# A change to a kernel

A Trainium2 kernel in raw Bass. Each change is traced through the code before it is run; then its result is given, and at the end why.

## The inputs

From the reference program:

~~~python
kernel_name = 'mk_sandwich_d1_jaxref_r8_205f3d'
~~~

The reference program's inputs, by name, type and shape:

~~~text
L0_attn_x: float32 [2, 1024, 128]
L0_attn_Wq: float32 [128, 128]
L0_attn_Wk: float32 [128, 128]
L0_attn_Wv: float32 [128, 256]
L0_attn_Wg: float32 [128, 256]
L0_attn_Wgk1: float32 [128, 16]
L0_attn_Wgk2: float32 [16, 128]
L0_attn_bgk2: float32 [128]
L0_attn_Wo: float32 [256, 128]
L0_attn_rms_w: float32 [64]
L0_ffn_wqkv: float32 [2, 128, 1536]
L0_ffn_q_scale: float32 [2, 64]
L0_ffn_k_scale: float32 [2, 64]
L0_ffn_wo: float32 [2, 512, 128]
L0_ffn_ln_g: float32 [2, 128]
L0_ffn_ln_b: float32 [2, 128]
L0_ffn_w1: float32 [2, 128, 682]
L0_ffn_b1: float32 [2, 682]
L0_ffn_w2: float32 [2, 341, 128]
L0_ffn_b2: float32 [2, 128]
~~~

## The kernel

This version passes the check below. Parts that the changes do not touch are left out, as marked.

~~~python
from contextlib import ExitStack
import concourse.bass as bass
from concourse import mybir
F32 = mybir.dt.float32
BF16 = mybir.dt.bfloat16
U32 = mybir.dt.uint32
ALU = mybir.AluOpType
ACT = mybir.ActivationFunctionType
AX = mybir.AxisListType
P = 128
EPS = 1e-5
LN2 = 0.6931471805599453
def wait(engine, semaphore, count):
    if isinstance(count, int) and count <= 0:
        return
    engine.wait_ge(semaphore, count)
def build_program(nc, x, Wq, Wk, Wv, Wg, Wgk1, Wgk2, bgk2, Wo, rms_w,
# ... lines 18 to 21 left out
    NT = B * TILES_PER_BATCH
# ... lines 23 to 28 left out
    DEPTH, _, QKV = wqkv.shape
# ... lines 30 to 34 left out
    HID = w2.shape[1]
    NJ = (HID + P - 1) // P
    ROWS = [min(P, HID - j * P) for j in range(NJ)]
    GROUP = 4
    assert B == 2 and D == P and 2 * CH == P and 2 * W == P
    ctx = ExitStack()
    with ctx:
        def sb(name, cols, dt=F32):
            return ctx.enter_context(nc.sbuf_tensor(name, [P, cols], dt))
# ... lines 44 to 57 left out
        scales = sb("scales", DEPTH * 2 * DH)
        wqk_sb = sb("wqk_sb", 2 * P)
        wvg_sb = sb("wvg_sb", 2 * GV)
        wgk1_sb = sb("wgk1_sb", RANK)
        wgk1_t = sb("wgk1_t", P)
# ... lines 63 to 71 stand in the diff
        wqkv_sb = sb("wqkv_sb", DEPTH * QKV)
        wo_sb = sb("wo_sb", DEPTH * PAIRS * D)
        w1_sb = sb("w1_sb", DEPTH * 2 * HID)
        w2_sb = sb("w2_sb", DEPTH * NJ * D)
        def b1_col(l, half, j):
            at = B1_AT + (l * 2 + half) * NJ + j
# ... lines 78 to 81 left out
        stream = [(ping, pong)[l % 2] for l in range(DEPTH + 1)]
# ... lines 83 to 86 left out
        hid = sb("hid", 2 * NJ * GROUP * P)
        gelu = sb("gelu", 2 * GROUP * P)
        PW, VW = B * P, B * GV
        a_t, v_sb = hid[:, 0:2 * VW], hid[:, NJ * GROUP * P:NJ * GROUP * P + 2 * VW]
# ... lines 91 to 139 left out
        mv_z = sb("mv_z", 2)
        ln_z = sb("ln_z", 1)
        rstd_z = sb("rstd_z", 1)
        zn = sb("zn", 2 * P)
        st_o = sb("st_o", NT * 6)
        mv_o = sb("mv_o", NT * 2)
        ln_o = sb("ln_o", NT)
        rstd_o = sb("rstd_o", NT)
        shift_o = sb("shift_o", NT)
        ON_ACT = 6
        xo, res = x_in, stream[DEPTH - 1]
        d = sems("d_ident d_const d_masks d_x0 d_x1 d_x2 d_low d_qk d_vg d_out_w d_gcols d_rms d_qkv d_cols d_scales d_tab d_ffn d_half d_out")
        s = sems(
# ... lines 153 to 157 left out
            "osq_ready oss_ready oln_ready or_ready og1_ready og2_ready ogt_done ogt_ready y_done y_stats y_aggr "
            "y_ln y_rstd yn_ready x1_ready f_stats f_aggr f_ln f_rstd xf_ready "
# ... lines 160 to 166 stand in the diff
            at = (n % B) * (T + 1) + (n // B) * P
            return h_t[:, at:at + P]
        block = ctx.enter_context(nc.Block())
        def iterate(engine, step, first=-2, end=NT + 2, before={}):
            for k in range(first, end):
                if k in before:
                    before[k]()
                step(k, k % 2)
        def staged(fn, k, parity, lag, *args):
# ... lines 176 to 178 left out
            fn(n, (parity + lag) % 2, *args)
        def paired(fn, k, lag):
            if 0 <= k + lag < NP:
                fn(k + lag, (k + lag) % 2)
# ... lines 183 to 189 left out
        def both(first, lo, hi):
            return psum[:, first * 512:(first + 2) * 512].rearrange("p (i x) -> p i x", i=2)[:, :, lo:hi]
# ... lines 192 to 198 stand in the diff
            return min(count, most) if isinstance(count, int) else count
        @block.sync
        def _(sp):
# ... lines 202 to 220 left out
            for l in range(DEPTH):
# ... lines 222 to 226 left out
            sp.dma_start(wqkv_sb[:, :].rearrange("p (l n) -> p l n", l=DEPTH),
                         wqkv.rearrange("l k n -> k l n")).then_inc(d["d_qkv"], 16)
            sp.dma_start(wo_sb[:, :].rearrange("p (l c n) -> p l c n", l=DEPTH, c=PAIRS),
                         wo.rearrange("l (c p) n -> p l c n", p=P)).then_inc(d["d_qkv"], 16)
            sp.dma_start(w1_sb[:, :].rearrange("p (l n) -> p l n", l=DEPTH),
                         w1.rearrange("l k n -> k l n")).then_inc(d["d_ffn"], 16)
            w2v = w2_sb[:, :].rearrange("p (l c n) -> p l c n", l=DEPTH, c=NJ)
            for l in range(DEPTH):
                sp.dma_start(w2v[:, l, 0:NJ - 1, :],
                             w2[l, 0:(NJ - 1) * P, :].rearrange("(c p) n -> p c n", p=P)).then_inc(d["d_ffn"], 16)
                sp.dma_start(w2v[0:ROWS[-1], l, NJ - 1, :], w2[l, (NJ - 1) * P:HID, :]).then_inc(d["d_ffn"], 16)
                sp.dma_start(w2v[ROWS[-1]:ROWS[-1] + 1, l, NJ - 1, :], b2[l:l + 1, :]).then_inc(d["d_ffn"], 16)
            with nc.allow_non_contiguous_dma(reason="per-partition columns of the small vectors"):
                sp.dma_start(columns[:, 4:4 + DEPTH], ln_g.rearrange("l p -> p l")).then_inc(d["d_cols"], 16)
                sp.dma_start(columns[:, 4 + DEPTH:4 + 2 * DEPTH],
                               ln_b.rearrange("l p -> p l")).then_inc(d["d_cols"], 16)
                for l in range(DEPTH):
                    for half in range(2):
                        at = B1_AT + (l * 2 + half) * NJ
                        sp.dma_start(columns[:, at:at + NJ - 1],
                                       b1[l, half * HID:half * HID + (NJ - 1) * P].rearrange("(j p) -> p j", p=P)
                                       ).then_inc(d["d_cols"], 16)
                        sp.dma_start(columns[0:ROWS[-1], at + NJ - 1:at + NJ],
                                       b1[l, half * HID + (NJ - 1) * P:(half + 1) * HID].rearrange("(p a) -> p a", a=1)
                                       ).then_inc(d["d_cols"], 16)
            for l in range(DEPTH):
                for n in range(NT):
                    N = NT * l + n
                    at = (n % 4) * D
                    sp.wait_ge(s["mid_ready"], N + 1)
                    wait(sp, s["zn_ready"], N - 3)
# ... lines 258 to 264 left out
            for g in range(NG - 1):
                sp.wait_ge(s["res_ready"], g + 1)
                for b in range(B):
                    t0 = g * GROUP // B
                    sp.dma_start(out[b, t0 * P:(t0 + GROUP // B) * P, :].rearrange("(t p) d -> p t d", p=P),
                                 ov[:, g * GROUP + b:(g + 1) * GROUP:B, :]).then_inc(d["d_out"], 16)
# ... lines 271 to 275 left out
            sp.wait_ge(d["d_out"], 16 * (B * (NG - 1) + 2))
        @block.gpsimd
        def _(pool):
# ... lines 279 to 298 left out
            def first_cos_table():
                pool.wait_ge(d["d_tab"], 2 * 16)
                pool.wait_ge(d["d_scales"], 2 * DEPTH * 16)
# ... lines 302 to 316 left out
            def decayed(o, u, par, c):
                pool.tensor_tensor(o.rearrange("p (b v) -> p b v", b=B), u[:, :].rearrange("p (b v) -> p b v", b=B),
                                   dlast[:, par * 2 * B + c:(par + 1) * 2 * B:2].unsqueeze(2).to_broadcast([P, B, GDV]),
                                   ALU.mult).then_inc(s[("s1_ready", "s0_ready")[c]], 1)
# ... lines 321 to 331 left out
            def gate_values(t, par):
# ... lines 333 to 335 left out
                pool.tensor_tensor(gate[:, c], gate_in[:, c], gate_sig[:, :], ALU.mult).then_inc(s["gate_ready"], 1)
            def gate_o(t, par):
# ... lines 338 to 341 left out
                pool.tensor_tensor(og2[:, c], og1[:, :], gate[:, c], ALU.mult).then_inc(s["og2_ready"], 1)
            def add_y(t, par):
                wait(pool, s["yn_ready"], t + 1)
                pool.tensor_tensor(pair_of(x_attn, t), pair_of(x_in, t), yn[:, par * PW:(par + 1) * PW], ALU.add
                                   ).then_inc(s["x1_ready"], 1)
            def normalise_f(t, par):
                wait(pool, s["f_rstd"], t + 1)
                for b in range(B):
                    at = par * B + b
                    ins = pool.tensor_scalar(tile_of(stream[0], t * B + b), tile_of(x_attn, t * B + b),
                                             mv_f[:, 2 * at:2 * at + 1], rstd_f[:, at:at + 1], ALU.subtract, ALU.mult)
# ... lines 353 to 363 left out
            iterate(pool, gla_step, first=-3, end=NP, before={4: first_cos_table, 6: lambda: sin_table(0)})
            normalise_f(NP - 2, NP % 2)
            for l in range(DEPTH):
                base = NT * l
                def rotate_add(n, par):
                    N = base + n
                    wait(pool, s["rot_ready"], N + 1)
                    wait(pool, s["qkt_done"], N - 1)
                    wait(pool, s["vup_ready"], base + max(n - 1, 0))
                    a, b, o = (t.rearrange("p (h e r) -> p h e r", e=2, r=DH // 2) for t in
                               (rot1[:, :], rot2[:, :], qr[:, par * 2 * INNER:(par + 1) * 2 * INNER]))
                    pool.tensor_tensor(o, a, b[:, :, ::-1, :], ALU.add).then_inc(s["add_ready"], 1)
                def scale_qk(n, par):
# ... lines 377 to 379 left out
                    wait(pool, s["vup_ready"], base + max(n - 1, 0))
                    a = qr[:, par * 2 * INNER:(par + 1) * 2 * INNER].rearrange("p (h e) -> p h e", e=DH)
                    pool.tensor_tensor(a, a, inv[:, :].unsqueeze(2).to_broadcast([P, 2 * AH, DH]), ALU.mult
                                       ).then_inc(s["qr_ready"], 1)
                def mix_values(n, par):
# ... lines 385 to 388 left out
                    pool.tensor_scalar(v_mix[0:W, (n % 4) * W_:(n % 4 + 1) * W_], v_cur[0:W, par * W_:(par + 1) * W_],
                                       1.0, 0.0, ALU.mult, ALU.add).then_inc(s["vlow_ready"], 1)
                def keep_values(n, par):
# ... lines 392 to 397 left out
                    pool.tensor_scalar(v_mix[W:P, at:at + W_], v_cur[W:P, par * W_:(par + 1) * W_], 1.0, 0.0, ALU.mult, ALU.add
                                       ).then_inc(s["vup_ready"], 1)
# ... lines 400 to 403 left out
                    staged(rotate_add, k, par, 2)
                step(-2, 0)
# ... lines 406 to 417 stand in the diff
                pool.wait_ge(s["xo_ready"], min(2 * (g + 1), ON_ACT // 2))
                wait(pool, s["xo_act_ready"], (g + 1) * GROUP - ON_ACT)
                pool.tensor_tensor(res[:, c], xo[:, c], x_attn[:, c], ALU.add).then_inc(s["res_ready"], 1)
        @block.tensor
        def _(pe):
# ... lines 423 to 531 left out
            def transpose_o(t, par):
                wait(pe, s["og2_ready"], t + 1)
                for i in range(2 * B):
                    ins = pe.transpose(bank[6 + i // 2][:, HC + i % 2 * P:HC + (i % 2 + 1) * P],
                                       og2[:, par * VW + i * P:par * VW + (i + 1) * P], ident)
                ins.then_inc(s["ogt_done"], 1)
# ... lines 538 to 563 left out
            iterate(pe, gla_step, first=-3, end=NP)
            gla_transpose_o, gla_project_out = transpose_o, project_out
# ... lines 566 to 572 stand in the diff
                    ins = mm(bank[block_banks(b)[half]][0:ROWS[j], :], w1_sb[:, at:at + ROWS[j]],
                             z_t[:, g * FB:(g + 1) * FB])
                ins.then_inc(s["h1_done"], 1)
            def hidden_products(m, g, half):
# ... lines 577 to 583 stand in the diff
                    o = bank[product_bank(g, half)][:, i * P:(i + 1) * P]
                    for j in range(NJ):
                        K = P if j < NJ - 1 else ROWS[j] + 1
                        at = ((G % 2) * NJ + j) * FB + i * P
# ... lines 588 to 603 stand in the diff
                base = NT * l
                wl = wqkv_sb[:, l * QKV:(l + 1) * QKV]
                def free_bank(n, gla, ffn, left=0):
                    if isinstance(n, int) and n == 0:
                        for name in gla if l == 0 else ():
                            pe.wait_ge(s[name], NP)
                        if l:
                            a_layer = {"hid_ready": NG * NJ, "ffn_ready": 2 * NG}[ffn]
                            pe.wait_ge(s[ffn], a_layer * l - left)
                def transpose_in(n, par):
                    N = base + n
                    free_bank(n, ("xnt_ready", "kabs_ready", "gmin_ready"), "hid_ready", NG * NJ - 4)
# ... lines 616 to 621 stand in the diff
                    wait(pe, s["z_ready"], N - 6)
                    pe.transpose(p_mix[:, 0:P], tile_of(stream[l], n), ident).then_inc(s["xtr_done"], 1)
                def project_qk(n, par):
                    N = base + n
                    wait(pe, s["ht_ready"], N + 1)
# ... lines 627 to 633 stand in the diff
                    N = base + n
                    free_bank(n, ("v_ready", "gin_ready"), "ffn_ready")
                    wait(pe, s["ht_ready"], N + 1)
                    wait(pe, s["vcur_ready"], N)
                    wait(pe, s["ot_ready"], N - 1)
                    mm(p_vo[:, :], h_cols(n), wl[:, 2 * INNER:3 * INNER]).then_inc(s["v_done"], 1)
                def transpose_qk(n, par):
                    N = base + n
                    free_bank(n, ("atm_ready", "kdtok_ready", "u1_ready"), "hid_ready")
                    wait(pe, s["qr_ready"], N + 1)
                    wait(pe, s["on_ready"], N - 1)
# ... lines 645 to 648 left out
                def scores(n, par):
# ... lines 650 to 654 left out
                    wait(pe, s["pt0_ready"], N)
                    wait(pe, s["pt1_ready"], N)
# ... lines 657 to 687 left out
                def weigh_values(n, par):
                    N = base + n
                    wait(pe, s["qkt_ready"], capped(N + 2, base + NT))
                    wait(pe, s["vcur_ready"], N + 1)
                    wait(pe, s["vlow_ready"], N + 1)
                    wait(pe, s["vup_ready"], base + max(n - 1, 0))
                    for a in range(2):
                        wait(pe, s[("pt0_ready", "pt1_ready")[a]], N + 1)
# ... lines 696 to 702 left out
                def transpose_o(n, par):
                    N = base + n
                    wait(pe, s["on_ready"], N + 1)
                    wait(pe, s["vcur_ready"], capped(N + 2, base + NT))
                    wait(pe, s["ot_ready"], N)
                    for c in range(PAIRS):
                        ins = pe.transpose(p_vo[:, c * P:(c + 1) * P], o_n[:, c * P:(c + 1) * P], ident)
                    ins.then_inc(s["ot_done"], 1)
                def project_o(n, par):
# ... lines 712 to 718 stand in the diff
                                 start=(c == 0), stop=(c == PAIRS - 1))
                    ins.then_inc(s["wo_done"], 1)
# ... lines 721 to 727 stand in the diff
                def attn_step(k, par):
                    staged(scores, k, par, 0)
# ... lines 730 to 733 left out
                    staged(project_o, k, par, -1)
                    staged(transpose_probs, k, par, 0)
# ... lines 736 to 754 stand in the diff
                        pe.wait_ge(d["d_qkv"], 32)
                        pe.wait_ge(s["yn_ready"], NP - 1)
                    transpose_in(0, 0)
                def enter_on():
# ... lines 759 to 772 stand in the diff
            act.dma_start(wqk_sb[:, P:2 * P], Wk).then_inc(d["d_qk"], 16)
            act.dma_start(wvg_sb[:, 0:GV], Wv).then_inc(d["d_vg"], 16)
            act.dma_start(wvg_sb[:, GV:2 * GV], Wg).then_inc(d["d_vg"], 16)
            act.preload_act_table_set("natural_log_exp_and_others")
# ... lines 777 to 855 left out
            def copy_o_t(t, par):
                wait(act, s["ogt_done"], t + 1)
                wait(act, s["y_done"], t - 1)
                act.activation(og_t[:, par * VW:(par + 1) * VW].rearrange("p (i x) -> p i x", i=2), both(6, HC, 512), ACT.Copy).then_inc(s["ogt_ready"], 1)
# ... lines 860 to 881 left out
            def gla_step(k, par):
# ... lines 883 to 887 left out
                paired(copy_o_t, k, -1)
# ... lines 889 to 902 left out
                paired(copy_xn_t, k, 2)
                paired(copy_v, k, 1)
# ... lines 905 to 922 stand in the diff
                base = NT * l
                def copy_h_t(n, par):
                    N = base + n
                    at = (n % B) * (T + 1) + (n // B) * P
                    wait(act, s["xtr_done"], N + 1)
                    if n == 0:
                        wait(act, s["v_done"], base)
                        wait(act, s["qk_done"], base)
                    act.activation(h_t[0:D // 2, at:at + P], p_mix[0:D // 2, 0:P], ACT.Copy)
                    act.activation(h_t[D // 2:P, at + 1:at + 1 + P], p_mix[D // 2:P, 0:P], ACT.Copy
                                   ).then_inc(s["ht_ready"], 1)
                def squares(n, par):
                    N = base + n
                    wait(act, s["rot_ready"], N + 1)
                    wait(act, s["ss_ready"], N)
                    act.activation(sq[:, :], p_qk[:, :], ACT.Square).then_inc(s["sq_ready"], 1)
# ... lines 939 to 959 left out
                def copy_probs_t(n, par):
                    N = base + n
                    wait(act, s["pv_done"], N)
                    for a in range(2):
                        wait(act, s[("pt0_done", "pt1_done")[a]], N + 1)
                        act.activation(probs_t[:, a * 512:(a + 1) * 512], p_sc[:, a * 512:(a + 1) * 512], ACT.Copy
                                       ).then_inc(s[("pt0_ready", "pt1_ready")[a]], 1)
                def copy_o_t(n, par):
                    N = base + n
                    wait(act, s["ot_done"], N + 1)
                    wait(act, s["wo_done"], N)
                    act.activation(o_t[:, :], p_vo[:, :], ACT.Copy).then_inc(s["ot_ready"], 1)
                def copy_v_cur(n, par):
# ... lines 973 to 976 left out
                    wait(act, s["vup_ready"], N - 1)
# ... lines 978 to 980 left out
                def ln_of_z(n, par):
                    N = base + n
                    wait(act, s["z_aggr"], N + 1)
                    act.activation(ln_z[:, :], mv_z[:, 1:2], ACT.Ln, bias=eps_col).then_inc(s["z_ln"], 1)
                def rstd_of_z(n, par):
                    N = base + n
                    wait(act, s["z_ln"], N + 1)
                    wait(act, s["zn_ready"], N)
                    act.activation(rstd_z[:, :], ln_z[:, :], ACT.Exp, scale=-0.5).then_inc(s["z_rstd"], 1)
                def copy_z_t(n, par):
                    N = base + n
                    wait(act, s["zt_done"], N + 1)
                    act.activation(z_t[:, bass.ds(n * P, P)], p_mix[:, 3 * P:4 * P], ACT.Identity,
                                   bias=lnb_col[l], scale=lng_col[l]).then_inc(s["z_ready"], 1)
                def attn_step(k, par):
                    staged(ln_of_squares, k, par, 1)
                    staged(inverse_norms, k, par, 1)
                    staged(copy_o_t, k, par, -1)
                    if k + 3 > 1:
                        staged(copy_h_t, k, par, 3)
# ... lines 1001 to 1003 left out
                    staged(rstd_of_z, k, par, -2)
                    staged(copy_qk_t, k, par, 1)
                    staged(copy_probs_t, k, par, 0)
# ... lines 1007 to 1022 stand in the diff
                act.activation(ln_o[:, n0:n1], mv_o[:, 2 * n0 + 1:2 * n1:2], ACT.Ln, bias=eps_col
                               ).then_inc(s["lno_ready"], 1)
                act.wait_ge(s["lno_ready"], i + 1)
                act.activation(rstd_o[:, n0:n1], ln_o[:, n0:n1], ACT.Exp, scale=-0.5).then_inc(s["rstdo_ready"], 1)
                if i == 0:
                    act.wait_ge(s["shifto_ready"], 1)
                    for n in range(ON_ACT, NT - GROUP):
                        act.activation(tile_of(xo, n), tile_of(stream[DEPTH], n), ACT.Identity,
                                       bias=shift_o[:, n:n + 1], scale=rstd_o[:, n:n + 1]
                                       ).then_inc(s["xo_act_ready"], 1)
        @block.vector
# ... lines 1034 to 1039 stand in the diff
            def stats(buf, st, t, par):
                for b in range(B):
# ... lines 1042 to 1058 left out
            def decay_min(t, par):
# ... lines 1060 to 1064 left out
                dve.tensor_scalar(gk_min[:, :], b_xg, bgk2_col, 0.0, ALU.add, ALU.min
                                  ).then_inc(s["gmin_ready"], 1)
            def decay_cumulate(t, par):
# ... lines 1068 to 1072 left out
                dve.tensor_tensor_scan(cum[:, :], keep, logsig[:, :], 0.0, ALU.mult, ALU.add
                                       ).then_inc(s["cum_ready"], 1)
            def decay_k(t, par):
# ... lines 1076 to 1079 left out
                dve.tensor_tensor(kd[:, par * PW:(par + 1) * PW], b_qk[:, PW:2 * PW], dec_k[:, :], ALU.mult
                                  ).then_inc(s["kd_ready"], 1)
            def decay_q(t, par):
# ... lines 1083 to 1085 left out
                dve.scalar_tensor_tensor(out=qg[:, par * PW:(par + 1) * PW], in0=b_qk[:, 0:PW], scalar=float(GDK) ** -0.5,
                                         in1=dec_q[:, :], op0=ALU.mult, op1=ALU.mult).then_inc(s["qg_ready"], 1)
# ... lines 1088 to 1095 left out
            def state_0(t, par):
# ... lines 1097 to 1102 left out
                dve.tensor_tensor(u_0[:, :], bank[5][:, HC:HC + B * GDV], state[:, at:at + B * GDV], ALU.add
                                  ).then_inc(s["u0_ready"], 1)
            def state_1(t, par):
# ... lines 1106 to 1108 left out
                dve.tensor_tensor(u_1[:, :], bank[4][:, HC:HC + B * GDV], state[:, at:at + B * GDV], ALU.add
# ... lines 1110 to 1117 left out
            def sum_o(t, par):
                wait(dve, s["osq_ready"], t + 1)
                wait(dve, s["oln_ready"], t)
                dve.tensor_reduce(o_ss[:, :], o_sq[:, :].rearrange("p (g v) -> p g v", v=GDV), AX.X, ALU.add
                                  ).then_inc(s["oss_ready"], 1)
            def scale_o(t, par):
                wait(dve, s["or_ready"], t + 1)
                wait(dve, s["og2_ready"], t)
                dve.tensor_tensor(og1[:, :].rearrange("p (g i v) -> p i g v", i=2, v=GDV),
                                  both(6, 0, HC).rearrange("p i (g v) -> p i g v", v=GDV),
                                  o_r[:, :].rearrange("p (i g) -> p i g", i=2).unsqueeze(3)
                                  .to_broadcast([P, 2, B * GH // 2, GDV]), ALU.mult).then_inc(s["og1_ready"], 1)
# ... lines 1130 to 1137 left out
            def normalise_y(t, par):
                wait(dve, s["y_rstd"], t + 1)
                wait(dve, s["x1_ready"], t - 1)
                for b in range(B):
                    at = par * B + b
                    ins = dve.tensor_scalar(yn[:, at * P:(at + 1) * P], y_cols(t)[:, b * D:(b + 1) * D], mv_y[:, 2 * at:2 * at + 1],
                                            rstd_y[:, at:at + 1], ALU.subtract, ALU.mult)
# ... lines 1145 to 1181 left out
            iterate(dve, gla_step, first=-3, end=NP, before={-2: copy_gate_weights, NP - 1: cast_consts})
            def add_ffn(m, g, half):
                G = m * NG + g
                n0 = g * GROUP + 2 * half
                dve.wait_ge(s["h2_done"], 2 * G + half + 1)
                dve.tensor_tensor(stream[m + 1][:, n0 * D:(n0 + 2) * D],
                                  bank[product_bank(g, half)][:, half * 2 * D:(half + 1) * 2 * D],
                                  middle[:, (n0 + 2) * D:(n0 + 4) * D], ALU.add).then_inc(s["ffn_ready"], 1)
                if m == DEPTH - 1:
                    dve.wait_ge(s["ffn_ready"], 2 * G + half + 1)
                    for n in (n0, n0 + 1):
                        dve.bn_stats(st_o[:, 6 * n:6 * n + 6], tile_of(stream[m + 1], n)).then_inc(s["sto_ready"], 1)
                    for n in (n0, n0 + 1):
                        dve.wait_ge(s["sto_ready"], n + 1)
                        dve.bn_aggr(mv_o[:, 2 * n:2 * n + 2], st_o[:, 6 * n:6 * n + 6]).then_inc(s["mvo_ready"], 1)
            def normalise_out(n):
                dve.wait_ge(s["rstdo_ready"], 1 if n < NT - GROUP else 2 + (n - (NT - GROUP)) // 2)
                for m in (n, n + 1):
# ... lines 1200 to 1208 stand in the diff
                            wait(dve, s["h2_done"], 2 * (m * NG + g - 1))
                        at = (((m * NG + g) % 2) * NJ + j) * FB
                        dve.scalar_tensor_tensor(out=hid[0:ROWS[j], at:at + FB],
                                                 in0=bank[block_banks(g * NJ + j)[0]][0:ROWS[j], :], scalar=b1_col(m, 0, j),
                                                 in1=gelu[0:ROWS[j], (i % 2) * FB:(i % 2 + 1) * FB],
# ... lines 1214 to 1234 stand in the diff
                base = NT * l
                def rotate(n, par):
                    N = base + n
                    if n == 0:
                        dve.wait_ge(s["table_ready"], l + 1)
                    wait(dve, s["qk_done"], N + 1)
                    wait(dve, s["add_ready"], N)
                    x = p_qk[:, :].rearrange("p (i h e) -> p i h e", i=2, e=DH)
                    for table, o in ((cos_t, rot1), (sin_t, rot2)):
                        tab = table[:, (n // B) * 2 * DH:(n // B + 1) * 2 * DH].rearrange("p (i e) -> p i e", i=2)
                        ins = dve.tensor_tensor(o[:, :].rearrange("p (i h e) -> p i h e", i=2, e=DH), x,
                                                tab.unsqueeze(2).to_broadcast([P, 2, AH, DH]), ALU.mult)
                    ins.then_inc(s["rot_ready"], 1)
                def sum_squares(n, par):
                    N = base + n
                    wait(dve, s["sq_ready"], N + 1)
                    wait(dve, s["ssc_ready"], N)
                    dve.tensor_reduce(ss[:, :], sq[:, :].rearrange("p (h e) -> p h e", e=DH), AX.X, ALU.add
                                      ).then_inc(s["ss_ready"], 1)
                def bound_squares(n, par):
                    N = base + n
                    wait(dve, s["ss_ready"], N + 1)
                    wait(dve, s["ssl_ready"], N)
                    dve.tensor_scalar(ssc[:, :], ss[:, :], 1e-24, None, ALU.max).then_inc(s["ssc_ready"], 1)
# ... lines 1259 to 1266 left out
                def subtract_max(n, par, a):
# ... lines 1268 to 1270 left out
                    dve.tensor_tensor(heads_of(probs, a, par * AH * P), heads_of(p_sc, a),
                                      neg_max[:, a * PAIRS:(a + 1) * PAIRS].unsqueeze(2).to_broadcast([P, PAIRS, P]), ALU.add
# ... lines 1273 to 1276 left out
                def row_reciprocals(n, par):
                    N = base + n
                    wait(dve, s["pv_done"], N + 1)
                    wait(dve, s["on_ready"], N)
                    dve.reciprocal(row_rec[:, :].rearrange("p (a c e) -> p a c e", a=2, e=1), weighed(DH, 1)
                                   ).then_inc(s["rec_ready"], 1)
                def normalise_o(n, par):
                    N = base + n
                    wait(dve, s["rec_ready"], N + 1)
                    wait(dve, s["ot_done"], N)
                    dve.tensor_tensor(o_n[:, :].rearrange("p (c a e) -> p a c e", a=2, e=DH), weighed(0, DH),
                                      row_rec[:, :].rearrange("p (a c) -> p a c", a=2).unsqueeze(3)
                                      .to_broadcast([P, 2, PAIRS, DH]), ALU.mult).then_inc(s["on_ready"], 1)
                def add_attention(n, par):
                    N = base + n
                    wait(dve, s["wo_done"], N + 1)
                    dve.tensor_tensor(middle[:, bass.ds((n + 2) * D, D)], p_mix[:, P:2 * P], tile_of(stream[l], n),
                                      ALU.add).then_inc(s["mid_ready"], 1)
                def stats_z(n, par):
                    N = base + n
                    wait(dve, d["d_half"], 48 * (N + 1))
                    wait(dve, s["z_aggr"], N)
                    dve.bn_stats(st_z[:, :], hcat[:, n % 4 * P:(n % 4 + 1) * P]).then_inc(s["z_stats"], 1)
                def aggregate_z(n, par):
                    N = base + n
                    wait(dve, s["z_stats"], N + 1)
                    wait(dve, s["zn_ready"], N)
                    dve.bn_aggr(mv_z[:, :], st_z[:, :]).then_inc(s["z_aggr"], 1)
                def normalise_z(n, par):
                    N = base + n
                    wait(dve, s["z_rstd"], N + 1)
                    wait(dve, s["zt_done"], N - 1)
                    dve.tensor_scalar(zn[:, par * P:(par + 1) * P], hcat[:, n % 4 * P:(n % 4 + 1) * P], mv_z[:, 0:1],
                                      rstd_z[:, :], ALU.subtract, ALU.mult).then_inc(s["zn_ready"], 1)
                def attn_step(k, par):
                    staged(row_reciprocals, k, par, -1)
                    staged(normalise_o, k, par, -1)
# ... lines 1314 to 1317 left out
                    staged(stats_z, k, par, -2)
                    staged(aggregate_z, k, par, -2)
                    staged(rotate, k, par, 2)
                    staged(normalise_z, k, par, -2)
# ... lines 1322 to 1336 stand in the diff
                c = slice(n * D, (n + 2) * D)
                dve.tensor_tensor(res[:, c], xo[:, c], x_attn[:, c], ALU.add).then_inc(s["last_res_ready"], 1)
# ... lines 1339 to 1353 left out
def rotary_tables(n, dh, window, qk_scale):
    import numpy as np
    half = np.arange(0, dh, 2, dtype=np.float32)
    freq = (np.float32(1.0) / np.power(np.float32(10000.0), half / np.float32(dh))).astype(np.float32)
# ... lines 1358 to 1360 left out
    base = ((half + np.float32(0.4 * dh)) / np.float32(1.4 * dh)).astype(np.float64)
# ... lines 1362 to 1367 left out
        both = np.stack([g * sc * qk_scale, g / sc], axis=1)
# ... lines 1369 to 1389 left out
~~~

## The check

Each version is built for the chip and then run in the instruction-level simulator with its race detector on. The run must end, and the outputs must be finite and agree with the reference within bounds. A version can fail by a data race, a semaphore race, a deadlock, NaN or inf, wrong values, a read of memory that it has not written, or a refusal by the build. The simulator fills memory that was never written with NaN and refuses most reads of bytes that still belong to an earlier tile.

## Change 1, to the kernel above

~~~diff
--- before.py
+++ after.py
@@ -63,9 +63,11 @@
         wgk2_sb = sb("wgk2_sb", P)
         wgk_sb = sb("wgk_sb", P)
         wout_sb = sb("wout_sb", 2 * D)
+        rstd_half = sb("rstd_half", 1)
         columns = sb("columns", 4 + 2 * DEPTH + DEPTH * 2 * NJ)
         bgk2_col, rms_col = columns[:, 0:1], columns[:, 1:2]
         eps_col, norm_bias_col = columns[:, 2:3], columns[:, 3:4]
+        half_power = rstd_half[:, :]
         lng_col = [columns[:, 4 + l:5 + l] for l in range(DEPTH)]
         lnb_col = [columns[:, 4 + DEPTH + l:5 + DEPTH + l] for l in range(DEPTH)]
         B1_AT = 4 + 2 * DEPTH
@@ -160,7 +162,7 @@
             "table_ready cos_ready xtr_done ht_ready qk_done rot_ready sq_ready ss_ready ssc_ready ssl_ready inv_ready "
             "add_ready qr_ready qkt_done qkt_ready v_done vcur_ready vlow_ready vup_ready sc_done max_ready sub_ready "
             "p_ready pt0_done pt1_done pt0_ready pt1_ready pv_done rec_ready on_ready ot_done ot_ready wo_done mid_ready "
-            "z_stats z_aggr z_ln z_rstd zn_ready zt_done z_ready "
+            "z_stats z_aggr z_ln z_rstd half_ready zn_ready zt_done z_ready "
             "h1_done gelu_ready hid_ready h2_done ffn_ready sto_ready mvo_ready "
             "lno_ready rstdo_ready shifto_ready xo_ready xo_act_ready res_ready last_res_ready")
         def h_cols(n):
@@ -192,7 +194,7 @@
         NG, FB = NT // GROUP, GROUP * P
         LAST = NT - 1
         def block_banks(i):
-            return ((1, 2), (6, 7), (4, 5), (0, 3))[i] if i < 4 else ((6, 7), (4, 5))[i % 2]
+            return ((1, 2), (6, 7), (4, 5), (1, 2))[i] if i < 4 else ((6, 7), (4, 5))[i % 2]
         def product_bank(g, half):
             return 7 if (g, half) == (NG - 1, 1) else 3
         def capped(count, most):
@@ -406,12 +408,21 @@
                 if l == 0:
                     add_y(NP - 1, (NP - 1) % 2)
                     normalise_f(NP - 1, (NP - 1) % 2)
+                def rstd_of_z(n):
+                    N = base + n
+                    wait(pool, s["z_ln"], N + 1)
+                    wait(pool, s["zn_ready"], N)
+                    pool.tensor_tensor(rstd_z[:, :], ln_z[:, :], half_power, ALU.pow).then_inc(s["z_rstd"], 1)
                 iterate(pool, step, first=-1, end=NT)
                 if l + 1 < DEPTH:
                     pool.wait_ge(s["rot_ready"], base + NT)
                     pool.wait_ge(s["vup_ready"], base + NT)
                     cos_table(l + 1)
                     sin_table(l + 1)
+                pool.wait_ge(s["half_ready"], 1)
+                pool.wait_ge(s["vup_ready"], base + NT)
+                for n in (NT - 2, NT - 1):
+                    rstd_of_z(n)
             pool.wait_ge(s["vup_ready"], DEPTH * NT)
             for g in range(NT // GROUP - 1):
                 c = slice(g * GROUP * D, (g + 1) * GROUP * D)
@@ -566,7 +577,9 @@
             def hidden_block(m, g, j):
                 i = (m * NG + g) * NJ + j
                 b = g * NJ + j
-                if b > 3:
+                if j == 0:
+                    pe.wait_ge(s["z_ready"], NT * m + (g + 1) * GROUP)
+                if b >= 3:
                     pe.wait_ge(s["hid_ready"], i - 1 if b > 5 else i - 2)
                 for half in (1, 0):
                     at = m * 2 * HID + half * HID + j * P
@@ -577,7 +590,7 @@
                 G = m * NG + g
                 pe.wait_ge(s["hid_ready"], (G + 1) * NJ)
                 if (g, half) == (0, 0):
-                    pe.wait_ge(s["hid_ready"], (G + 1) * NJ + 1)
+                    pe.wait_ge(s["ot_ready"], NT * (m + 1))
                 elif product_bank(g, half) == product_bank(0, 0):
                     wait(pe, s["ffn_ready"], 2 * G + half)
                 for i in (2 * half, 2 * half + 1):
@@ -588,16 +601,15 @@
                         ins = mm(o, hid[0:K, at:at + P], w2_sb[0:K, (m * NJ + j) * D:(m * NJ + j + 1) * D],
                                  start=(j == 0), stop=(j == NJ - 1))
                 ins.then_inc(s["h2_done"], 1)
-            def feed_forward(m, *first_tile):
-                pe.wait_ge(s["z_ready"], NT * (m + 1))
-                for g in range(NG):
+            def feed_forward(m, groups, beside):
+                for g in groups:
                     for j in range(NJ):
-                        if g == NG - 2 and j > 0 and first_tile:
-                            first_tile[j - 1]()
-                        if g > 0:
-                            hidden_block(m, g, j)
+                        for fn in beside.get((g, j), ()):
+                            fn()
+                        hidden_block(m, g, j)
                         if g > 0 and j > 0:
                             hidden_products(m, g - 1, j - 1)
+            def last_products(m):
                 hidden_products(m, NG - 1, 0)
                 hidden_products(m, NG - 1, 1)
             for l in range(DEPTH):
@@ -616,6 +628,8 @@
                     if l == 0:
                         pe.wait_ge(s["xf_ready"], n // B + 1)
                     elif n in (0, 2, GROUP):
+                        if n == 0:
+                            pe.wait_ge(s["z_ready"], base)
                         pe.wait_ge(s["ffn_ready"], 2 * NG * (l - 1) + {0: 1, 2: 2, GROUP: 2 * NG}[n])
                     wait(pe, s["ht_ready"], N)
                     wait(pe, s["mid_ready"], N - 4)
@@ -627,7 +641,7 @@
                     wait(pe, s["sq_ready"], N)
                     wait(pe, s["rot_ready"], N)
                     free_bank(n, ("qg_ready", "kd_ready", "v_ready", "gin_ready"), "hid_ready",
-                              NG * NJ - 1)
+                              NG * NJ - 4)
                     mm(p_qk[:, 0:INNER], h_cols(n), wl[:, 0:INNER])
                     mm(p_qk[:, INNER:2 * INNER], h_cols(n), wl[:, INNER:2 * INNER]).then_inc(s["qk_done"], 1)
                 def project_v(n, par):
@@ -712,7 +726,7 @@
                     N = base + n
                     wait(pe, s["ot_ready"], N + 1)
                     wait(pe, s["ht_ready"], capped(N + 5, base + NT))
-                    wait(pe, s["z_ready"], N - 2)
+                    wait(pe, s["z_ready"], N - 2 if n < NT - 1 else N - 1)
                     wait(pe, s["mid_ready"], N)
                     for c in range(PAIRS):
                         ins = mm(p_mix[:, P:2 * P], o_t[:, c * P:(c + 1) * P], wo_sb[:, (l * PAIRS + c) * D:(l * PAIRS + c + 1) * D],
@@ -721,7 +735,7 @@
                 def transpose_z(n, par):
                     N = base + n
                     wait(pe, s["zn_ready"], N + 1)
-                    wait(pe, s["mid_ready"], capped(N + 3, base + NT))
+                    wait(pe, s["mid_ready"], base + min(n + 3 if n < NT - 3 else n + 2, NT))
                     wait(pe, s["ht_ready"], capped(N + 7, base + NT))
                     wait(pe, s["z_ready"], N)
                     pe.transpose(p_mix[:, 3 * P:4 * P], zn[:, par * P:(par + 1) * P], ident).then_inc(s["zt_done"], 1)
@@ -736,19 +750,24 @@
                     staged(project_v, k, par, 1)
                     staged(transpose_z, k, par, -3)
                     staged(weigh_values, k, par, 0)
-                def early_blocks():
-                    if l == 0:
-                        pe.wait_ge(d["d_ffn"], 16 * 7)
-                    pe.wait_ge(s["z_ready"], base + GROUP)
-                    pe.wait_ge(s["rot_ready"], base + NT)
-                    pe.wait_ge(s["sq_ready"], base + NT)
-                    hidden_block(l, 0, 0)
-                    pe.wait_ge(s["pt0_ready"], base + NT)
-                    pe.wait_ge(s["pt1_ready"], base + NT)
-                    hidden_block(l, 0, 1)
-                def last_early_block():
-                    pe.wait_ge(s["on_ready"], base + NT)
-                    hidden_block(l, 0, 2)
+                def drain():
+                    last = NT - 1
+                    def first_block():
+                        transpose_z(last - 2, (last - 2) % 2)
+                        if l == 0:
+                            pe.wait_ge(d["d_ffn"], 16 * 7)
+                        pe.wait_ge(s["rot_ready"], base + NT)
+                        pe.wait_ge(s["sq_ready"], base + NT)
+                    def second_block():
+                        transpose_o(last, last % 2)
+                        pe.wait_ge(s["pt0_ready"], base + NT)
+                        pe.wait_ge(s["pt1_ready"], base + NT)
+                    def third_block():
+                        project_o(last, last % 2)
+                        pe.wait_ge(s["on_ready"], base + NT)
+                    feed_forward(l, (0, 1), {(0, 0): (first_block,), (0, 1): (second_block,), (0, 2): (third_block,),
+                                             (1, 0): (lambda: transpose_z(last - 1, (last - 1) % 2),),
+                                             (1, 2): (lambda: transpose_z(last, last % 2),)})
                 def enter():
                     if l == 0:
                         pe.wait_ge(s["zero_pool"], 1)
@@ -759,14 +778,17 @@
                     project_qk(0, 0)
                     transpose_in(1, 1)
                 if l:
-                    feed_forward(l - 1, enter, enter_on)
+                    feed_forward(l - 1, range(2, NG), {(NG - 2, 1): (enter,), (NG - 2, 2): (enter_on,)})
+                    last_products(l - 1)
                 else:
                     enter()
                     enter_on()
                     gla_transpose_o(NP - 1, (NP - 1) % 2)
                     gla_project_out(NP - 1, (NP - 1) % 2)
-                iterate(pe, attn_step, first=-1, end=NT + 3, before={NT: early_blocks, NT + 1: last_early_block})
-            feed_forward(DEPTH - 1)
+                iterate(pe, attn_step, first=-1, end=NT)
+                drain()
+            feed_forward(DEPTH - 1, range(2, NG), {})
+            last_products(DEPTH - 1)
         @block.scalar
         def _(act):
             act.dma_start(wqk_sb[:, 0:P], Wq).then_inc(d["d_qk"], 16)
@@ -905,18 +927,17 @@
             act.wait_ge(s["col_consts"], 2)
             iterate(act, gla_step, first=-3, end=NP, before={0: scale_out_weights})
             gla_o_t = copy_o_t
-            def feed_forward(m, *first_tile):
-                for g in range(NG):
+            def feed_forward(m, groups, beside):
+                for g in groups:
                     for j in range(NJ):
-                        if first_tile and (g, j) in ((NG - 2, 1), (NG - 1, 0), (NG - 1, 2)):
-                            first_tile[{(NG - 2, 1): 0, (NG - 1, 0): 1, (NG - 1, 2): 2}[g, j]]()
+                        for fn in beside.get((g, j), ()):
+                            fn()
                         i = (m * NG + g) * NJ + j
                         act.wait_ge(s["h1_done"], i + 1)
                         wait(act, s["hid_ready"], i - 1)
                         act.activation(gelu[0:ROWS[j], (i % 2) * FB:(i % 2 + 1) * FB],
                                        bank[block_banks(g * NJ + j)[1]][0:ROWS[j], :], ACT.Gelu, bias=b1_col(m, 1, j)
                                        ).then_inc(s["gelu_ready"], 1)
-                act.preload_act_table_set("natural_log_exp_and_others")
             act.wait_ge(s["zero_pool"], 1)
             act.wait_ge(d["d_cols"], 10 * 16)
             for l in range(DEPTH):
@@ -1007,16 +1028,27 @@
                     staged(squares, k, par, 2)
                     staged(copy_v_cur, k, par, 1)
                     staged(copy_z_t, k, par, -3)
+                def drain():
+                    last = NT - 1
+                    copy_z_t(last - 2, (last - 2) % 2)
+                    act.preload_act_table_set("gelu_and_others")
+                    feed_forward(l, (0, 1), {(0, 1): (lambda: copy_o_t(last, last % 2),),
+                                             (1, 0): (lambda: copy_z_t(last - 1, (last - 1) % 2),),
+                                             (1, 2): (lambda: copy_z_t(last, last % 2),)})
                 if l:
-                    feed_forward(l - 1, lambda: copy_h_t(0, 0), lambda: copy_h_t(1, 1), lambda: squares(0, 0))
+                    feed_forward(l - 1, range(2, NG), {(NG - 2, 1): (lambda: copy_h_t(0, 0),), (NG - 1, 0): (lambda: copy_h_t(1, 1),),
+                                                       (NG - 1, 2): (lambda: squares(0, 0),)})
+                    act.preload_act_table_set("natural_log_exp_and_others")
                 else:
                     last = NP - 1
                     for stage, n in ((copy_h_t, 0), (gla_o_t, last), (ln_of_f, last - 1), (rstd_of_f, last - 1),
                                      (copy_h_t, 1), (ln_of_y, last), (rstd_of_y, last),
                                      (squares, 0), (ln_of_f, last), (rstd_of_f, last)):
                         stage(n, n % 2)
-                iterate(act, attn_step, first=-1, end=NT + 4)
-            feed_forward(DEPTH - 1)
+                iterate(act, attn_step, first=-1, end=NT)
+                drain()
+            feed_forward(DEPTH - 1, range(2, NG), {})
+            act.preload_act_table_set("natural_log_exp_and_others")
             bounds = [0] + list(range(NT - GROUP, NT + 1, 2))
             for i, (n0, n1) in enumerate(zip(bounds, bounds[1:])):
                 act.wait_ge(s["mvo_ready"], n1)
@@ -1034,6 +1066,7 @@
         def _(dve):
             dve.memset(eps_col, EPS).then_inc(s["col_consts"], 1)
             dve.memset(norm_bias_col, 15 * LN2).then_inc(s["col_consts"], 1)
+            dve.memset(half_power, -0.5).then_inc(s["half_ready"], 1)
             dve.memset(state[:, 0:B * GDV], 0.0).then_inc(s["zero_state"], 1)
             dve.memset(a_t, 0.0).then_inc(s["zero_scores"], 1)
             b_xg, b_qk, b_vg = bank[0][:, 0:PW], bank[1], psum[:, 1024:2048]
@@ -1200,9 +1233,11 @@
                     ins = dve.tensor_scalar(tile_of(xo, m), tile_of(stream[DEPTH], m), mv_o[:, 2 * m:2 * m + 1],
                                             rstd_o[:, m:m + 1], ALU.subtract, ALU.mult)
                 ins.then_inc(s["xo_ready"], 1)
-            def feed_forward(m, *first_tile):
-                for g in range(NG):
+            def feed_forward(m, groups, beside):
+                for g in groups:
                     for j in range(NJ):
+                        for fn in beside.get((g, j), ()):
+                            fn()
                         i = (m * NG + g) * NJ + j
                         dve.wait_ge(s["gelu_ready"], i + 1)
                         if j == 0:
@@ -1214,21 +1249,13 @@
                                                  op0=ALU.add, op1=ALU.mult).then_inc(s["hid_ready"], 1)
                         if g and j > 0:
                             add_ffn(m, g - 1, j - 1)
-                    if first_tile and g == NG - 2:
-                        for stage in first_tile[0]:
-                            stage(0, 0)
-                if m == DEPTH - 1:
-                    dve.wait_ge(s["rstdo_ready"], 1)
-                    dve.scalar_tensor_tensor(out=shift_o[:, 0:NT - GROUP], in0=mv_o[:, 0:2 * (NT - GROUP):2], scalar=-1.0,
-                                             in1=rstd_o[:, 0:NT - GROUP], op0=ALU.mult, op1=ALU.mult
-                                             ).then_inc(s["shifto_ready"], 1)
-                    for n in range(0, ON_ACT, 2):
-                        normalise_out(n)
-                for half in range(2):
-                    for stage in first_tile[half + 1:half + 2]:
-                        for fn in stage:
-                            fn(0, 0)
-                    add_ffn(m, NG - 1, half)
+            def out_of_first_groups():
+                dve.wait_ge(s["rstdo_ready"], 1)
+                dve.scalar_tensor_tensor(out=shift_o[:, 0:NT - GROUP], in0=mv_o[:, 0:2 * (NT - GROUP):2], scalar=-1.0,
+                                         in1=rstd_o[:, 0:NT - GROUP], op0=ALU.mult, op1=ALU.mult
+                                         ).then_inc(s["shifto_ready"], 1)
+                for n in range(0, ON_ACT, 2):
+                    normalise_out(n)
             dve.wait_ge(d["d_cols"], 10 * 16)
             dve.wait_ge(s["zero_pool"], 1)
             for l in range(DEPTH):
@@ -1322,15 +1349,38 @@
                     staged(add_attention, k, par, -1)
                     staged(sum_squares, k, par, 2)
                     staged(bound_squares, k, par, 2)
+                def variance_z(n, par):
+                    N = base + n
+                    wait(dve, s["z_aggr"], N + 1)
+                    wait(dve, s["z_rstd"], N)
+                    dve.tensor_scalar(ln_z[:, :], mv_z[:, 1:2], EPS, None, ALU.add).then_inc(s["z_ln"], 1)
+                def normalised(n):
+                    for stage in (stats_z, aggregate_z, variance_z, normalise_z):
+                        stage(n, n % 2)
+                def drain():
+                    last = NT - 1
+                    def last_outputs():
+                        row_reciprocals(last, last % 2)
+                        normalise_o(last, last % 2)
+                    feed_forward(l, (0, 1), {(0, 0): (last_outputs,), (0, 1): (lambda: normalised(last - 1),),
+                                             (0, 2): (lambda: add_attention(last, last % 2),), (1, 1): (lambda: normalised(last),)})
                 if l:
-                    feed_forward(l - 1, (rotate,), (sum_squares, bound_squares), ())
+                    feed_forward(l - 1, range(2, NG), {(NG - 1, 0): (lambda: rotate(0, 0),)})
+                    sum_squares(0, 0)
+                    bound_squares(0, 0)
+                    add_ffn(l - 1, NG - 1, 0)
+                    add_ffn(l - 1, NG - 1, 1)
                 else:
                     last = NP - 1
                     for stage, n in ((stats_y, last), (aggregate_y, last), (rotate, 0), (normalise_y, last),
                                      (sum_squares, 0), (bound_squares, 0), (stats_f, last), (aggregate_f, last)):
                         stage(n, n % 2)
-                iterate(dve, attn_step, first=-1, end=NT + 3)
-            feed_forward(DEPTH - 1)
+                iterate(dve, attn_step, first=-1, end=NT)
+                drain()
+            feed_forward(DEPTH - 1, range(2, NG), {})
+            out_of_first_groups()
+            add_ffn(DEPTH - 1, NG - 1, 0)
+            add_ffn(DEPTH - 1, NG - 1, 1)
             for n in range(NT - GROUP, NT, 2):
                 normalise_out(n)
                 dve.wait_ge(s["xo_ready"], (ON_ACT + n - (NT - GROUP)) // 2 + 1)
~~~

### Trace

1. Hunks in order.
- SBUF: `rstd_half`, one fp32 column, named `half_power`. New semaphore `half_ready`.
- `block_banks(3)`: (0,3) becomes (1,2).
- Pool: `rstd_of_z` for tiles NT-2 and NT-1 through `ALU.pow`, after the tables of the next layer.
- PE `hidden_block`: a `z_ready` wait per group, and `b >= 3`. `hidden_products`: `ot_ready` replaces `hid_ready`. `feed_forward` is split into groups, with `last_products`.
- PE waits: `transpose_in` gains `z_ready` base; `project_qk` uses `NG * NJ - 4`; `project_o` and `transpose_z` change at the end; `drain` replaces the early blocks.
- ACT: `feed_forward` by groups, `drain`, table preloads moved.
- DVE: memset of `half_power`, `variance_z`, `normalised`, `drain`, `out_of_first_groups`.

2. Sizes. `16 * 7` on `d_ffn` is 1 + 3·DEPTH DMAs, so DEPTH = 2. `add_ffn(m, g - 1, j - 1)` with two halves gives NJ = 3. GLA's `before` key 6 below NP, with groups of four, needs NT of at least 16; with NT = 16, NP = 8 and NG = 4. Then `range(2, NG)` is (2, 3), and the `beside` keys (2,1), (2,2), (3,0), (3,2) all occur. No `enter` is skipped.

3. Are any stages lost by ending at `NT`? The last trip is k = 15. On ACT, `copy_o_t` (lag -1) reaches 14 and `copy_z_t` (-3) reaches 12; `drain` does o 15 and z 13, 14, 15. `rstd_of_z` (-2) reaches 13, and Pool does 14 and 15. On DVE, `row_reciprocals`, `normalise_o` and `add_attention` lack 15, and the z chain lacks 14 and 15; all are in `drain`. On PE, `project_o` lacks 15 and `transpose_z` lacks 13 to 15; all are there. The lags of `ln_of_z` and PE's `transpose_o` are in left-out lines; the printed neighbours agree with -2 and -1.

4. The new z chain. `variance_z(14)` writes `ln_z` after `z_aggr` 15 and `z_rstd` 14, so ACT's read of `ln_z` for 13 is over. Pool waits `z_ln` 15 and `zn_ready` 14, so DVE has read the old `rstd_z`. `normalise_z(14)` waits `z_rstd` 15. For 15 every value is one higher. Then ACT's `ln_of_z(0)` in layer 1 waits `z_aggr` 17, and `aggregate_z` waits `zn_ready` 16, which follows Pool's `z_rstd` 16. Memory is ordered.

5. `z_ln` and `z_rstd` now have two incrementing engines. Could a wait be met by the wrong one? DVE's 15th `z_ln` follows `z_rstd` 14, hence ACT's 14th. Pool's 15th `z_rstd` follows that. The hand-back in layer 1 goes through `zn_ready` 16. Each threshold has one producer.

6. Operands. `half_power` is written by the DVE memset before `half_ready`, and Pool waits 1. All three Pool operands are fp32 SBUF [P,1], and no PSUM is involved. The Trainium skill does not say which ALU operations Pool's `tensor_tensor` takes, and no printed line refuses `pow`. The value is (var + EPS)^-0.5, equal to the Exp(-0.5·Ln) form. `variance_z` follows the shape of `bound_squares`.

7. Drain deadlock, layer 0 values.
- PE (0,0): `transpose_z(13)` wants `zn_ready` 14 (DVE, k = 15), `mid_ready` 15 (n = 13 takes n+2; `add_attention(14)` at k = 15) and `z_ready` 13 (ACT, k = 15). Then block 0 into banks 1 and 2.
- DVE (0,0): `last_outputs` needs `pv_done` 16 and `ot_done` 15, both from PE's k = 15. ACT copies z 13, then gelu 0.
- PE (0,1): `transpose_o(15)` has `on_ready` 16. ACT `copy_o_t(15)` follows, then gelu 1. DVE `normalised(14)` needs `d_half` 48·15, sent after `mid_ready` 15, and Pool's result. Pool waits only `vup_ready`, `rot_ready`, `half_ready` and the tables beforehand.
- PE (0,2): `project_o(15)` needs `ot_ready` 16 and `z_ready` 14. DVE `add_attention(15)` then gives `mid_ready` 16.
- PE (1,0): `transpose_z(14)` has `zn_ready` 15 and `mid_ready` 16. Block 3 needs `z_ready` 8 and `hid_ready` 1.
- DVE (1,1): `normalised(15)` needs `d_half` 48·16 and `zt_done` 14, then gelu 4. PE (1,1) issues block 4 at `hid_ready` 2 and the first products at `ot_ready` 16.
- PE (1,2): `transpose_z(15)` has `zn_ready` 16; ACT copies it, then gelu 5.
No wait looks forward in a cycle. The old `mid_ready` of `transpose_z(13)`, 16, would have looked forward to `add_attention(15)`; the changed line avoids it.

8. Bank 0 (`p_mix`). PE, ACT and DVE all touch it, and the Trainium skill's PSUM page makes any two engines on one bank and quadrant a collision, even at disjoint columns. `project_o(15)` waits `z_ready` 14, so ACT's copy of z 13 is over; this is what `N - 1` adds. DVE's read after `wo_done` 16 has no PE writer beside it, since `transpose_z(14)` waits `mid_ready` 16. `transpose_z(15)` waits `z_ready` 15. Layer 1's `transpose_in(0)` waits `z_ready` 16, which covers the last copy.

9. The other banks. Block 3 reuses banks 1 and 2 after `hid_ready` 1, when DVE has read bank 1 and, before it, gelu 0 bank 2. `project_qk` of layer 1 waits 12 - 8 = 4, so block 3 is consumed. Block 4 (6,7) waits 2, block 5 (4,5) waits 3, block 6 waits 5. Product bank 3 follows `ot_ready` 16, the last `p_vo` read, then `ffn_ready` 2G + half. Bank 7 at (3,1) follows `hid_ready` 12. `project_v` still waits `ffn_ready` 8. These all hold.

10. The removed full `z_ready` wait. Group g reads `z_t` columns for tiles 4g to 4g+3 and waits 4(g+1): 4, 8, 12, 16. Group 0's first block stands after the `d_ffn` wait. `add_ffn(0, 0, 0)` at (1,1) comes after `normalised(15)` in DVE's order, so every `middle` tile has been fetched by its DMA before `stream[m + 1]` is written, whatever the buffers share.

11. Entry to layer 1. `transpose_in(0)` at (2,1) needs `ffn_ready` 1, already given. ACT copies h at (2,1), PE projects at (2,2), DVE rotates at (3,0), ACT squares at (3,2), and DVE sums after its loop. Each follows its producer. `table_ready` 2 comes from Pool before its two late z tiles.

12. The end. `out_of_first_groups` needs `mvo_ready` 12, given by `add_ffn(1, 2, 1)` in trip (3,2). ACT reloads the log/exp set before its Ln. Copy and Identity in the drain are fillers of every set by the skill's activation page, so the early gelu preload does not spoil them.

13. Weighing. The riskiest access is bank 0 in the drain, and `wait(pe, s["z_ready"], N - 2 if n < NT - 1 else N - 1)` closes it. The remaining doubt is `ALU.pow` on Pool and the left-out lags. The forecast is that this version will pass.

Verdict before the run: it passes the check (chance of passing: 82 in 100).

### Result

The version passed the check. It also gave the right result on a Trainium2 chip.

## Why change 1 passed

A near version failed with a data race:

~~~text
RaceCondition: Serialization hazard (Pool instruction with Q7 core 0 reading SBUF partitions 64-79 then Pool instruction with Q7 core 4 reading SBUF partitions 64-79): the earlier instruction is Pool instruction #225 and engine Pool is only synchronized with Pool instructions through #224 when the current instruction issues; two Q7 cores both reading, or both writing, the same 16 SBUF partitions at the same time can corrupt data and hang the Pool engine (seen on trn2 hardware). Make the Pool engine wait for the earlier instruction's completion before it issues the current one.
Earlier instruction:
[cut]
~~~

From that version to this one:

~~~diff
--- before.py
+++ after.py
@@ -421,4 +421,5 @@
                     sin_table(l + 1)
                 pool.wait_ge(s["half_ready"], 1)
+                pool.wait_ge(s["vup_ready"], base + NT)
                 for n in (NT - 2, NT - 1):
                     rstd_of_z(n)
~~~

The easiest place to break was Pool's hand-over to its two late tiles. `keep_values` works on `v_cur[W:P, ...]`; `2 * W == P` gives W = 64, and cores count from the operand's start, so core 0 reads partitions 64-79. `rstd_of_z` reads `ln_z[:, :]` from partition 0, where core 4 has 64-79.

The passing line is `pool.wait_ge(s["vup_ready"], base + NT)` before the loop: `keep_values` increments `vup_ready`, so its last instruction is complete. Without it the near run stopped on core 0, then core 4, both reading 64-79, with Pool synchronised only through #224. The message is cut, so #225 is likely the last `keep_values`. The layer is likely the last, since under `if l + 1 < DEPTH` the same wait already stands.

No other wait replaces it: `half_ready` marks a DVE memset, and the z chain of tile 14 needs no `keep_values` of tile 15. The deciding rule, that two cores must not read the same 16 partitions at once, comes from the message. The Trainium skill's GPSIMD page supports it in part: consecutive Pool instructions are no barrier between cores, though its warning concerns stale reads.

The trace in hindsight. The forecast was right. The steps are incomplete, though: step 7 names the deciding wait only in passing ("Pool waits only `vup_ready`") while looking for a deadlock, and steps 4 to 6 check Pool's new instructions against DVE and ACT, not against the preceding Pool instruction. Step 13 put the risk in bank 0; its ordering holds on a recount (`z_ready` 14 before `project_o(15)`, `mid_ready` 16 before `transpose_z(14)`). The result settles the doubt over `ALU.pow` on Pool, in the simulator and on a chip. Step 3's lags of `ln_of_z` and PE's `transpose_o`, and step 2's NT = 16, rest partly on left-out lines.

To carry over. When a change adds a Pool instruction, compare its operands' start partition with that of the Pool instruction before it; where the starts differ and the partitions overlap, look for a wait on the earlier one's completion on every path, the last loop trip included.
